# A change to a kernel

A Trainium2 kernel in raw Bass. Each change is traced through the code before it is run; then its result is given, and at the end why.

## The inputs

From the reference program:

~~~python
kernel_name = 'mk_prb_d1_jaxref_r8_79e585'
~~~

The reference program's inputs, by name, type and shape:

~~~text
L0_attn_X: float32 [2, 1024, 128]
L0_attn_Wq: float32 [16, 128, 128]
L0_attn_bq: float32 [16, 128]
L0_attn_Wk: float32 [16, 128, 128]
L0_attn_bk: float32 [16, 128]
L0_attn_Wv: float32 [16, 128, 64]
L0_attn_bv: float32 [16, 64]
L0_attn_Wo: float32 [1024, 128]
L0_attn_bo: float32 [128]
L0_attn_gamma: float32 [128]
L0_attn_beta: float32 [128]
L0_attn_lam: float32 []
L0_ffn_alpha: float32 []
L0_ffn_w_gate: float32 [128, 8]
L0_ffn_b_gate: float32 [8]
L0_ffn_W1m: float32 [128, 512]
L0_ffn_b1m: float32 [512]
L0_ffn_W2m: float32 [512, 128]
L0_ffn_b2m: float32 [128]
L0_ffn_W1e: float32 [8, 128, 512]
L0_ffn_b1e: float32 [8, 512]
L0_ffn_W2e: float32 [8, 512, 128]
L0_ffn_b2e: float32 [8, 128]
~~~

## The kernel

This version passes the check below.

~~~python
from contextlib import ExitStack
import concourse.bass as bass
from concourse import mybir
F32 = mybir.dt.float32
F32R = mybir.dt.float32r
U32 = mybir.dt.uint32
ALU = mybir.AluOpType
ACT = mybir.ActivationFunctionType
AX = mybir.AxisListType
P = 128
B, S, E = 2, 1024, 128
H, D = 16, 64
TOK = B * S
NT = TOK // P
TB = S // P
IT = B * H
STEPS = IT * TB
QB = 4
KC = S // P
HID, NEXP, TOPK = 512, 8, 2
HC = HID // P
SETS = 1 + B * TOPK
LAG = 3
BANK = 512
UNITS = B * (1 + TOPK) * HC
SET_STEPS = 3 + 2 * SETS + 4 * B
OUT_LAG = 4
SQRT_AT = 5
BODY = 2 * TB
PROJ_AT = (2, 6)
SPLIT_W_AT = 7
W_COLS = 5 * D
LN_EPS = 1e-5
OUT_SCALE = 0.2
QK_SCALE = 0.125
def build(nc, X, Wq, bq, Wk, bk, Wv, bv, Wo, bo, gamma, beta, lam,
          alpha, w_gate, b_gate, W1m, b1m, W2m, b2m, W1e, b1e, W2e, b2e, out):
    v_scratch = nc.dram_tensor("v_scratch", (NT, P, H * D), F32, kind="Internal").ap()
    gate_scratch = nc.dram_tensor("gate_scratch", (1, B * TOPK), F32, kind="Internal").ap()
    with ExitStack() as ctx:
        def sb(name, cols, dt=F32):
            return ctx.enter_context(nc.sbuf_tensor(name, [P, cols], dt))
        def sem(name):
            return ctx.enter_context(nc.semaphore(name))
        x_all = sb("x_all", NT * E)
        x3 = x_all[:, :].rearrange("p (t e) -> p t e", e=E)
        xT_hi = sb("xT_hi", TOK, F32R)
        xT_lo = sb("xT_lo", TOK, F32R)
        y_acc = sb("y_acc", NT * E)
        y3 = y_acc[:, :].rearrange("p (t e) -> p t e", e=E)
        wo_dup = sb("wo_dup", H * E)
        wo3 = wo_dup[:, :].rearrange("p (h e) -> p h e", e=E)
        work = sb("work", 4096)
        pt = sb("pt", 8192)
        q_hi, q_lo = sb("q_hi", 2 * S, F32R), sb("q_lo", 2 * S, F32R)
        qx_hi, qx_lo = sb("qx_hi", 2 * S, F32R), sb("qx_lo", 2 * S, F32R)
        k_hi, k_lo = sb("k_hi", 2 * S, F32R), sb("k_lo", 2 * S, F32R)
        v_h = sb("v_h", 2 * KC * D)
        p_mix = sb("p_mix", 4 * S)
        o_t = sb("o_t", 2 * BANK)
        ident = sb("ident", P)
        w1_raw = sb("w1_raw", SETS * HID)
        w2 = sb("w2", SETS * HC * E)
        wqk_raw = sb("wqk_raw", W_COLS)
        wqk_hi = sb("wqk_hi", W_COLS, F32R)
        wqk_lo = sb("wqk_lo", W_COLS, F32R)
        qk_bias = sb("qk_bias", 6 * H)
        bq_in, bk_in, bkx_in = (qk_bias[:, i * H:(i + 1) * H] for i in range(3))
        bias_of = qk_bias[:, 3 * H:6 * H]
        b1_col = sb("b1_col", SETS * HC)
        b2_bc = sb("b2_bc", SETS * E)
        gb_bc = sb("gb_bc", 3 * E)
        small = sb("small", 256)
        top_idx = sb("top_idx", 8, U32)
        sum_x, mean_x, var_x = (small[:, i * NT:(i + 1) * NT] for i in range(3))
        std_x, rstd_x, tmp_x = (small[:, i * NT:(i + 1) * NT] for i in range(3, 6))
        rowsum = small[:, 96:100]
        mean_tok = small[:, 100:102]
        lam_neg = small[:, 102:103]
        a_mix = small[:, 103:104]
        a_rest = small[:, 104:105]
        coef = small[:, 105:105 + SETS]
        gates = small[:, 116:120]
        logit, prob = small[0:B, 120:128], small[0:B, 128:136]
        lg_max, lg_sum = small[0:B, 136:137], small[0:B, 137:138]
        top8 = small[0:B, 138:146]
        gate_w = small[0:B, 146:148]
        bg_bc = small[0:B, 148:156]
        neg_max = small[:, 160:164]
        l_sum = small[:, 164:172]
        l1_neg = small[:, 172:176]
        l_inv = small[:, 176:176 + 32]
        wg = small[:, 208:216]
        lam_in = small[:, 216:217]
        al_in = small[:, 217:218]
        bias_now = [small[:, 236 + 3 * i:239 + 3 * i] for i in range(2)]
        zero, eighth = small[:, 242:243], small[:, 243:244]
        e2_buf = work[:, :]
        pt4 = pt[:, :].rearrange("p (n c q) -> p n c q", n=2, c=KC)
        vh4 = v_h[:, :].rearrange("p (n c d) -> p n c d", n=2, c=KC)
        bv_bc = o_t[:, :]
        wv_raw = w1_raw[:, 0:H * D]
        wv_hi, wv_lo = k_hi[:, S:S + H * D], k_lo[:, S:S + H * D]
        v_st = pt[:, :].rearrange("p (t n) -> p t n", t=TB)
        w1_hi, w1_lo = ([t[i // 2][:, i % 2 * HID:(i % 2 + 1) * HID] for i in range(SETS)]
                        for t in ((q_hi, qx_hi, k_hi), (q_lo, qx_lo, k_lo)))
        hidden = [pt[:, i * S:(i + 1) * S] for i in range(4)]
        y_sq = pt[:, 4 * S:6 * S].rearrange("p (t e) -> p t e", e=E)
        w1r3 = w1_raw[:, :].rearrange("p (s n) -> p s n", s=SETS)
        w24 = w2[:, :].rearrange("p (s c e) -> p s c e", s=SETS, c=HC)
        ps = ctx.enter_context(nc.psum_tensor("ps", [P, 8 * BANK], F32))
        slot = [ps[:, i * S:(i + 1) * S] for i in range(3)]
        pt_ps = ps[:, 6 * BANK:7 * BANK]
        o_ps = ps[:, 7 * BANK:8 * BANK]
        x_loaded = [sem(f"x_loaded{b}") for b in range(B)]
        small_loaded, bias_loaded = sem("small_loaded"), sem("bias_loaded")
        wv_loaded, wo_loaded, experts_loaded = sem("wv_loaded"), sem("wo_loaded"), sem("experts_loaded")
        id_ready, ln_step, sqrt_done = sem("id_ready"), sem("ln_step"), sem("sqrt_done")
        xn_ready, xt_ps, xt_hi, xt_lo = sem("xn_ready"), sem("xt_ps"), sem("xt_hi"), sem("xt_lo")
        wv_split, v_mm, v_evac = sem("wv_split"), sem("v_mm"), sem("v_evac")
        v_stored = [sem(f"v_stored{i}") for i in range(TB)]
        route, route_mm, route_act = sem("route"), sem("route_mm"), sem("route_act")
        gates_out, gates_in, set_step = sem("gates_out"), sem("gates_in"), sem("set_step")
        bias_table, bias_ready = sem("bias_table"), sem("bias_ready")
        w_loaded, w_split, proj_mm = sem("w_loaded"), sem("w_split"), sem("proj_mm")
        hi_done, lo_done, q_crossed = sem("hi_done"), sem("lo_done"), sem("q_crossed")
        v_loaded = [sem(f"v_loaded{i}") for i in range(2)]
        s_ready, max_done, exp_done = sem("s_ready"), sem("max_done"), sem("exp_done")
        recip_done = sem("recip_done")
        scaled, mix_done = sem("scaled"), sem("mix_done")
        pt_ready, pt_evac = sem("pt_ready"), sem("pt_evac")
        pv_done, o_evac, y_mm, y_evac = sem("pv_done"), sem("o_evac"), sem("y_mm"), sem("y_evac")
        w1_split, h_mm = sem("w1_split"), sem("h_mm")
        h_done, out_mm, f_out = sem("h_done"), sem("out_mm"), sem("f_out")
        y_started, lny, lny_sqrt = sem("y_started"), sem("lny"), sem("lny_sqrt")
        stored = sem("stored")
        def after(eng, s, count):
            if not isinstance(count, int) or count > 0:
                eng.wait_ge(s, count)
        def now(g, k, lag=0):
            return not isinstance(g, int) or 0 <= g * BODY + k - lag < STEPS
        def attention(eng, step, lag, beside=None):
            for k in range(BODY):
                step(0, k)
            with eng.Fori(1, STEPS // BODY - 1) as g:
                for k in range(BODY):
                    step(g, k)
            for k in range(BODY):
                step(STEPS // BODY - 1, k)
            for k in range(lag):
                step(STEPS // BODY, k)
                if beside:
                    beside(k)
        TILES = []
        for k in range(BODY):
            TILES += [(k, 0), (k, 1)] + [(k, "proj")] * (k % TB in PROJ_AT)
        SLOT = {tile: n % 3 for n, tile in enumerate(TILES)}
        assert len(TILES) % 3 == 0
        def slot_free(g, tile):
            n = TILES.index(tile) - 3
            g, (k, what) = (g, TILES[n]) if n >= 0 else (g - 1, TILES[n])
            if isinstance(g, int) and (g < 0 or (what == "proj" and not now(g, k, -TB))):
                return None
            if what == "proj":
                return lo_done, 2 * (2 * g + k // TB) + 3 + PROJ_AT.index(k % TB)
            return exp_done, 2 * (g * BODY + k) + what + 1
        block = ctx.enter_context(nc.Block())
        @block.sync
        def _(sp):
            xv = X.rearrange("b (t p) e -> p (b t) e", p=P)
            for b in range(B):
                sp.dma_start(x3[:, b * TB:(b + 1) * TB, :], xv[:, b * TB:(b + 1) * TB, :]).then_inc(x_loaded[b], 16)
            sp.dma_start(wv_raw.rearrange("p (h d) -> p h d", h=H), Wv.rearrange("h e d -> e h d"))\
                .then_inc(wv_loaded, 16)
            sp.dma_start(bv_bc, bv.rearrange("h d -> (h d)").partition_broadcast(P)).then_inc(bias_loaded, 16)
            for i, v in enumerate((gamma, beta, bo)):
                sp.dma_start(gb_bc[:, i * E:(i + 1) * E], v.partition_broadcast(P)).then_inc(bias_loaded, 16)
            for half in range(2):
                sp.dma_start(wo3[half * D:(half + 1) * D, :, :], Wo.rearrange("(h d) e -> d h e", d=D))\
                    .then_inc(wo_loaded, 16)
            def load_set(s_, w1, b1, w2_, b2):
                sp.dma_start(w1r3[:, s_, :], w1).then_inc(experts_loaded, 16)
                sp.dma_start(w24[:, s_, :, :], w2_.rearrange("(c p) e -> p c e", p=P)).then_inc(experts_loaded, 16)
                sp.dma_start(b1_col[:, s_ * HC:(s_ + 1) * HC], b1).then_inc(experts_loaded, 16)
                sp.dma_start(b2_bc[:, s_ * E:(s_ + 1) * E], b2.partition_broadcast(P)).then_inc(experts_loaded, 16)
            sp.wait_ge(wv_split, 2)
            load_set(0, W1m, b1m, W2m, b2m)
            def cross_q(par):
                cols = slice(par * S, (par + 1) * S)
                for part, crossed in ((q_hi, qx_hi), (q_lo, qx_lo)):
                    for half in range(2):
                        sp.dma_start(crossed[half * D:(half + 1) * D, cols].bitcast(F32),
                                     part[(1 - half) * D:(2 - half) * D, cols].bitcast(F32)).then_inc(q_crossed, 16)
            def load_v(b, h, par):
                sp.dma_start(v_h[:, par * KC * D:(par + 1) * KC * D].rearrange("p (c d) -> p c d", d=D),
                             v_scratch.rearrange("(b c) p (h d) -> b h p c d", b=B, d=D)
                             [bass.ds(b, 1), bass.ds(h, 1), :, :, :].rearrange("o u p c d -> (o u p) c d"))\
                    .then_inc(v_loaded[par], 16)
            def load_w(h):
                for col, src, cols in ((0, Wk, P), (P, Wk, D), (P + D, Wq, P)):
                    sp.dma_start(wqk_raw[:, col:col + cols],
                                 src[bass.ds(h, 1), :, 0:cols].rearrange("o e c -> (o e) c")).then_inc(w_loaded, 16)
            sp.wait_ge(lo_done, 1)
            cross_q(0)
            sp.wait_ge(w_split, 3)
            load_w(1)
            for i in range(NT):
                sp.wait_ge(v_evac, 2 * i + 2)
                sp.dma_start(v_scratch[i, :, :], v_st[:, i % TB, :]).then_inc(v_stored[i % TB], 16)
            sp.wait_ge(w_split, 6)
            load_w(2)
            sp.wait_ge(route, 14)
            sp.dma_start(gate_scratch.rearrange("o (b k) -> (o b) k", b=B), gate_w).then_inc(gates_out, 16)
            for b in range(B):
                for c in range(TOPK):
                    e = sp.value_load(top_idx[b:b + 1, c:c + 1], min_val=0, max_val=NEXP - 1)
                    load_set(1 + TOPK * b + c, W1e[bass.ds(e, 1), :, :].rearrange("o a n -> (o a) n"),
                             b1e[bass.ds(e, 1), :, :].rearrange("o p c -> (o p) c"),
                             W2e[bass.ds(e, 1), :, :].rearrange("o n e -> (o n) e"),
                             b2e[bass.ds(e, 1), :].rearrange("o n -> (o n)"))
            sp.wait_ge(gates_out, 16)
            sp.dma_start(gates, gate_scratch.rearrange("o n -> (o n)").partition_broadcast(P))\
                .then_inc(gates_in, 16)
            for v in v_stored:
                sp.wait_ge(v, 16 * B)
            load_v(0, 0, 0)
            def prepare(b, n, par):
                h, next_h = n - b * H, (n + 2) % H if isinstance(n, int) else n + 2 - b * H
                sp.wait_ge(lo_done, 2 * n + 1)
                cross_q(par)
                after(sp, pv_done, 2 * n - 2)
                load_v(b, h, par)
                if isinstance(n, int) and n + 2 >= IT:
                    return
                sp.wait_ge(w_split, 3 * n + 6)
                load_w(next_h)
            prepare(0, 1, 1)
            for b in range(B):
                with sp.Fori(b * H // 2 + (b == 0), (b + 1) * H // 2 - 1) as g:
                    for par in range(2):
                        prepare(b, 2 * g + par, par)
                for par in range(2):
                    prepare(b, (b + 1) * H - 2 + par, par)
            ov = out.rearrange("b (t p) e -> p (b t) e", p=P)
            for i in range(NT // 4):
                sp.wait_ge(f_out, i + 1)
                sp.dma_start(ov[:, 4 * i:4 * i + 4, :], y3[:, 4 * i:4 * i + 4, :]).then_inc(stored, 16)
            sp.wait_ge(stored, 16 * NT // 4)
        @block.gpsimd
        def _(pool):
            pool.memset(ident[:, :], 0.0).then_inc(id_ready, 1)
            pool.wait_ge(id_ready, 1)
            pool.affine_select(out=ident[:, :], in_=ident[:, :], compare_op=ALU.not_equal, fill=1.0,
                               base=0, pattern=[[-1, P]], channel_multiplier=1).then_inc(id_ready, 1)
            pool.dma_start(wg, w_gate).then_inc(small_loaded, 16)
            pool.dma_start(bg_bc, b_gate.partition_broadcast(B)).then_inc(small_loaded, 16)
            pool.dma_start(lam_in, lam.partition_broadcast(P)).then_inc(small_loaded, 16)
            pool.dma_start(al_in, alpha.partition_broadcast(P)).then_inc(small_loaded, 16)
            pool.memset(zero, 0.0).then_inc(id_ready, 1)
            pool.memset(eighth, QK_SCALE).then_inc(id_ready, 1)
            pool.wait_ge(wv_loaded, 16)
            pool.tensor_copy(wv_hi, wv_raw).then_inc(wv_split, 1)
            pool.wait_ge(wv_split, 1)
            pool.tensor_tensor(wv_lo, wv_raw, wv_hi.bitcast(F32), ALU.subtract).then_inc(wv_split, 1)
            def split_w(n):
                pool.wait_ge(w_loaded, 48 * (n + 1))
                pool.tensor_tensor(wqk_raw[:, 3 * D:], wqk_raw[:, 3 * D:], eighth.to_broadcast([P, P]), ALU.mult)\
                    .then_inc(w_split, 1)
                after(pool, proj_mm, 2 * n)
                pool.wait_ge(w_split, 3 * n + 1)
                pool.tensor_tensor(wqk_hi[:, :], wqk_raw[:, :], zero.to_broadcast([P, W_COLS]), ALU.subtract)\
                    .then_inc(w_split, 1)
                pool.wait_ge(w_split, 3 * n + 2)
                pool.tensor_tensor(wqk_lo[:, :], wqk_raw[:, :], wqk_hi[:, :].bitcast(F32), ALU.subtract)\
                    .then_inc(w_split, 1)
            def start_y():
                pool.wait_ge(bias_loaded, 128)
                pool.tensor_copy(y3, gb_bc[:, 2 * E:3 * E].unsqueeze(1).to_broadcast([P, NT, E]))\
                    .then_inc(y_started, 1)
            bias = b2_bc[:, :].rearrange("p (s e) -> p s e", s=SETS)
            def set_weights():
                pool.wait_ge(gates_in, 16)
                pool.tensor_scalar(coef[:, 1:SETS], gates, a_rest, None, ALU.mult).then_inc(set_step, 1)
                pool.tensor_copy(coef[:, 0:1], a_mix).then_inc(set_step, 1)
                pool.wait_ge(set_step, 2)
                pool.tensor_scalar(gb_bc[:, 0:2 * E], gb_bc[:, 0:2 * E], OUT_SCALE, None, ALU.mult)\
                    .then_inc(set_step, 1)
                pool.wait_ge(experts_loaded, 64 * SETS)
                for s_ in range(SETS):
                    pool.tensor_scalar(bias[:, s_, :], bias[:, s_, :], coef[:, s_:s_ + 1], None, ALU.mult)\
                        .then_inc(set_step, 1)
            def add_biases(b):
                done = 3 + SETS + 4 * b
                first = bias[:, 1 + TOPK * b, :]
                for v in (bias[:, 2 + TOPK * b, :], bias[:, 0, :], gb_bc[:, E:2 * E]):
                    pool.wait_ge(set_step, done)
                    pool.tensor_tensor(first, first, v, ALU.add).then_inc(set_step, 1)
                    done += 1
                pool.wait_ge(set_step, done)
                xb = x3[:, b * TB:(b + 1) * TB, :]
                pool.tensor_tensor(xb, xb, first.unsqueeze(1).to_broadcast([P, TB, E]), ALU.add)\
                    .then_inc(set_step, 1)
            def scale_w2(s_):
                part = w2[:, s_ * HC * E:(s_ + 1) * HC * E]
                pool.tensor_scalar(part, part, coef[:, s_:s_ + 1], None, ALU.mult).then_inc(set_step, 1)
            pool.wait_ge(id_ready, 4)
            split_w(0)
            start_y()
            split_w(1)
            def step(g, k):
                n, km = g * BODY + k, (k - 1) % BODY
                if now(g, k, 1):
                    e1 = p_mix[:, km % 4 * S:(km % 4 + 1) * S]
                    e2 = e2_buf[:, km % 4 * S:(km % 4 + 1) * S]
                    pool.wait_ge(recip_done, 2 * n)
                    pool.tensor_scalar(e2, e2, l_inv[:, 2 * km + 1:2 * km + 2], l1_neg[:, km % 4:km % 4 + 1],
                                       ALU.mult, ALU.mult).then_inc(scaled, 1)
                    pool.wait_ge(scaled, n)
                    pool.tensor_tensor(e1, e1, e2, ALU.add).then_inc(mix_done, 1)
                if k % TB == SPLIT_W_AT and now(g, k, -2 * TB):
                    split_w(g * 2 + k // TB + 2)
                if isinstance(g, int) and g == 0:
                    if k == 6:
                        set_weights()
                    if 7 <= k < 7 + B:
                        add_biases(k - 7)
                    if 7 + B <= k < 7 + B + SETS:
                        scale_w2(k - 7 - B)
                s_ = k - TB - 1
                if isinstance(g, int) and g == STEPS // BODY - 1 and 0 <= s_ < SETS:
                    pool.wait_ge(s_ready, 2 * TB * (IT - 1))
                    pool.tensor_tensor(w1_hi[s_], w1r3[:, s_, :], zero.to_broadcast([P, HID]), ALU.subtract)\
                        .then_inc(w1_split, 1)
                    pool.wait_ge(w1_split, 2 * s_ + 1)
                    pool.tensor_tensor(w1_lo[s_], w1r3[:, s_, :], w1_hi[s_].bitcast(F32), ALU.subtract)\
                        .then_inc(w1_split, 1)
            for n in range(STEPS + 1):
                step(n // BODY, n % BODY)
        @block.tensor
        def _(pe):
            pe.wait_ge(id_ready, 2)
            def turn_x(b):
                pe.wait_ge(xn_ready, b + 1)
                for i in range(b * TB, (b + 1) * TB):
                    mm = pe.transpose(ps[:, i * P:(i + 1) * P], p_mix[:, i * E:(i + 1) * E], ident[:, :])
                    if i % 4 == 3:
                        mm.then_inc(xt_ps, 1)
            def proj(n, w, into):
                t0 = n // H * S
                pe.wait_ge(w_split, 3 * n + 3)
                for j, (wt, a) in enumerate(((wqk_hi, xT_hi), (wqk_lo, xT_hi), (wqk_hi, xT_lo))):
                    for half in range(2):
                        col = half * D if w else 3 * D
                        mm = pe.matmul(into[:, half * BANK:(half + 1) * BANK], wt[:, col:col + P],
                                       a[:, bass.ds(t0 + half * BANK, BANK)], start=j == 0, stop=j == 2)
                mm.then_inc(proj_mm, 1)
            turn_x(0)
            pe.wait_ge(xt_lo, 2)
            proj(0, 0, slot[0])
            proj(0, 1, slot[2])
            turn_x(1)
            pe.wait_ge(wv_split, 2)
            for i in range(NT):
                for hv in range(2):
                    u = 2 * i + hv
                    bank = 4 + (u + 2) % 4
                    if u == 2:
                        pe.wait_ge(lo_done, 2)
                    if u % 8 == 0:
                        pe.wait_ge(xt_lo, i // 4 + 1)
                    if u == 10:
                        pe.wait_ge(route, 2)
                        pe.wait_ge(small_loaded, 64)
                        pe.matmul(ps[0:B, 2 * BANK:2 * BANK + NEXP], mean_tok, wg, start=True, stop=True)\
                            .then_inc(route_mm, 1)
                    after(pe, v_evac, u - 3)
                    for j, (a, w) in enumerate(((xT_hi, wv_hi), (xT_lo, wv_hi), (xT_hi, wv_lo))):
                        mm = pe.matmul(ps[:, bank * BANK:(bank + 1) * BANK], a[:, i * P:(i + 1) * P],
                                       w[:, hv * BANK:(hv + 1) * BANK], start=j == 0, stop=j == 2)
                    mm.then_inc(v_mm, 1)
            pe.wait_ge(v_evac, 2 * NT)
            def scores(g, k, s):
                tile = (k, s)
                free = slot_free(g, tile)
                if free:
                    pe.wait_ge(*free)
                q0, k0 = k // TB * S + (k % TB) * P, k // TB * S
                for t, (a, ax, b) in enumerate(((q_hi, qx_hi, k_hi), (q_lo, qx_lo, k_hi), (q_hi, qx_hi, k_lo))):
                    for half in range(2):
                        r = (s + half) % 2
                        rows = slice(r * D, (r + 1) * D)
                        mm = pe.matmul(slot[SLOT[tile]][:, half * BANK:(half + 1) * BANK],
                                       (ax if half else a)[rows, q0:q0 + P],
                                       b[rows, k0 + half * BANK:k0 + (half + 1) * BANK], start=t == 0, stop=t == 2)
                mm.then_inc(s_ready, 1)
            def turn(g, k, half):
                n = g * BODY + k - LAG
                if half == 0:
                    pe.wait_ge(mix_done, n + 1)
                after(pe, pt_evac, 2 * n + half)
                pe.nop(nofuse=True)
                rows = slice(half * D, (half + 1) * D)
                for c in range(KC):
                    col = (k - LAG) % 4 * S + c * P
                    mm = pe.transpose(pt_ps[:, c * D:(c + 1) * D], p_mix[rows, col:col + P], ident[rows, rows])
                mm.then_inc(pt_ready, 1)
            def pv(g, kb, c0):
                blk = g * (BODY // QB) + kb
                if c0 == 0:
                    pe.wait_ge(pt_evac, 2 * QB * (blk + 1))
                    after(pe, y_evac, blk)
                    if kb % 2 == 0:
                        pe.wait_ge(v_loaded[kb // 2], 16 * (g + 1))
                for c in (c0, c0 + 1):
                    half = c % 2
                    mm = pe.matmul(o_ps[half * D:(half + 1) * D, :], vh4[:, (kb // 2) % 2, c, :],
                                   pt4[:, kb % 2, c, :], start=c < 2, stop=c >= KC - 2,
                                   skip_group_check=True)
                if c0 == KC - 2:
                    mm.then_inc(pv_done, 1)
            def out_proj(g, kb):
                head = (g * 2 + kb // 2 - 1) % H
                pe.wait_ge(o_evac, g * (BODY // QB) + kb - 1)
                for t in range(QB):
                    col = (kb % 2) * BANK + t * P
                    mm = pe.matmul(o_ps[:, t * E:(t + 1) * E], o_t[:, col:col + P],
                                   wo_dup[:, bass.ds(head * E, E)], start=True, stop=True, skip_group_check=True)
                mm.then_inc(y_mm, 1)
            def step(g, k):
                kb, j = divmod(k, QB)
                if now(g, k):
                    if k % TB == 0:
                        pe.wait_ge(lo_done, 2 * (g * 2 + k // TB) + 2)
                        pe.wait_ge(q_crossed, 64 * (g * 2 + k // TB + 1))
                    scores(g, k, 0)
                    if j != 2:
                        scores(g, k, 1)
                if now(g, k, LAG):
                    turn(g, k, 0)
                if j == 2 and now(g, k):
                    scores(g, k, 1)
                back = 1 if j == 3 else 2
                if j in (3, 0) and now(g, k - j, back * QB):
                    pv(g, kb - back, 0 if j == 3 else 4)
                    pv(g, kb - back, 2 if j == 3 else 6)
                if j == 1 and now(g, k - j, 2 * QB):
                    out_proj(g, kb)
                if k % TB in PROJ_AT and now(g, k, -TB):
                    free = slot_free(g, (k, "proj"))
                    if free:
                        pe.wait_ge(*free)
                    proj(g * 2 + k // TB + 1, PROJ_AT.index(k % TB), slot[SLOT[k, "proj"]])
                if now(g, k, LAG):
                    turn(g, k, 1)
            def hidden_mm(u):
                b, i = divmod(u, (1 + TOPK) * HC)
                f, c = divmod(i, HC)
                set_ = 0 if f == 0 else TOPK * b + f
                after(pe, h_done, u - 2)
                for j, (w, a) in enumerate(((w1_hi, xT_hi), (w1_lo, xT_hi), (w1_hi, xT_lo))):
                    for half in range(2):
                        t0 = b * S + half * BANK
                        mm = pe.matmul(slot[u % 3][:, half * BANK:(half + 1) * BANK],
                                       w[set_][:, c * P:(c + 1) * P],
                                       a[:, t0:t0 + BANK], start=j == 0, stop=j == 2)
                mm.then_inc(h_mm, 1)
            def output_mm(u):
                b, i = divmod(u, (1 + TOPK) * HC)
                f, c = divmod(i, HC)
                pe.wait_ge(h_done, u + 1)
                if i == 0:
                    after(pe, f_out, 2 * b)
                for t in range(TB):
                    out_ps = ps[:, 6 * BANK + t * E:6 * BANK + (t + 1) * E]
                    mm = pe.matmul(out_ps, hidden[u % 4][:, t * P:(t + 1) * P],
                                   w24[:, 0 if f == 0 else TOPK * b + f, c, :],
                                   start=i == 0 and t % 4 == 0, stop=i == (1 + TOPK) * HC - 1,
                                   skip_group_check=True)
                mm.then_inc(out_mm, 1)
            def start_hidden(k):
                if k == 1:
                    pe.wait_ge(exp_done, 2 * STEPS)
                    pe.wait_ge(w1_split, 2 * SETS)
                if 1 <= k <= OUT_LAG:
                    hidden_mm(k - 1)
            pe.wait_ge(wo_loaded, 32)
            attention(pe, step, QB + 3, start_hidden)
            switch = UNITS // B + OUT_LAG
            for u in range(OUT_LAG, UNITS + OUT_LAG):
                if u < UNITS and u != switch + 1:
                    hidden_mm(u)
                if u == switch:
                    hidden_mm(u + 1)
                if u == OUT_LAG:
                    pe.wait_ge(y_evac, STEPS // QB)
                    pe.wait_ge(set_step, SET_STEPS)
                if u >= OUT_LAG:
                    output_mm(u - OUT_LAG)
        @block.scalar
        def _(act):
            act.dma_start(bq_in, bq).then_inc(bias_loaded, 16)
            act.dma_start(bk_in, bk).then_inc(bias_loaded, 16)
            for half in range(2):
                act.dma_start(bkx_in[half * D:(half + 1) * D, :], bk[(1 - half) * D:(2 - half) * D, :])\
                    .then_inc(bias_loaded, 16)
            for col, src, cols in ((0, Wk, P), (P, Wk, D), (P + D, Wq, P)):
                act.dma_start(wqk_raw[:, col:col + cols], src[0, :, 0:cols]).then_inc(w_loaded, 16)
            def high_x(i):
                act.wait_ge(xt_ps, i + 1)
                act.activation(xT_hi[:, i * BANK:(i + 1) * BANK], ps[:, i * BANK:(i + 1) * BANK], ACT.Copy,
                               accum_out=rowsum[:, i:i + 1]).then_inc(xt_hi, 1)
            for b in range(B):
                act.wait_ge(ln_step, 10 * b + 6)
                act.activation(std_x[:, b * TB:(b + 1) * TB], var_x[:, b * TB:(b + 1) * TB], ACT.Sqrt)\
                    .then_inc(sqrt_done, 1)
                if b == 0:
                    high_x(0)
                    high_x(1)
            act.wait_ge(bias_loaded, 128)
            bias3 = bias_of.rearrange("p (h w) -> p h w", w=3)
            act.mul(bias3[:, :, 0], bq_in, QK_SCALE).then_inc(bias_table, 1)
            act.activation(bias3[:, :, 1], bk_in, ACT.Copy).then_inc(bias_table, 1)
            act.activation(bias3[:, :, 2], bkx_in, ACT.Copy).then_inc(bias_table, 1)
            act.wait_ge(bias_table, 3)
            def next_bias(n, par):
                act.activation(bias_now[par], bias_of[:, bass.ds(n % H * 3, 3)], ACT.Copy).then_inc(bias_ready, 1)
            def high_part(n, par, w, tile):
                act.wait_ge(bias_ready, n + 1)
                act.wait_ge(proj_mm, 2 * n + 1 + w)
                if w == 0:
                    act.activation(q_hi[:, par * S:(par + 1) * S], tile, ACT.Identity, bias=bias_now[par][:, 0:1],
                                   scale=1.0).then_inc(hi_done, 1)
                else:
                    for half in range(2):
                        hi = act.activation(k_hi[:, par * S + half * BANK:par * S + (half + 1) * BANK],
                                            tile[:, half * BANK:(half + 1) * BANK], ACT.Identity,
                                            bias=bias_now[par][:, 1 + half:2 + half], scale=1.0)
                    hi.then_inc(hi_done, 1)
            next_bias(0, 0)
            high_part(0, 0, 0, slot[0])
            high_part(0, 0, 1, slot[2])
            high_x(2)
            high_x(3)
            act.wait_ge(route, 5)
            act.activation(prob, logit, ACT.Exp, bias=lg_max, scale=1.0, accum_out=lg_sum).then_inc(route_act, 1)
            def exps(g, k, s):
                n = g * BODY + k
                act.wait_ge(max_done, 2 * n + s + 1)
                if s == 0:
                    after(act, pt_ready, 2 * (n - 3))
                else:
                    after(act, mix_done, n - 3)
                m, l = (k % 2) * 2 + s, (k % 4) * 2 + s
                act.activation((p_mix, e2_buf)[s][:, k % 4 * S:(k % 4 + 1) * S], slot[SLOT[k, s]], ACT.Exp,
                               bias=neg_max[:, m:m + 1], scale=1.0, accum_out=l_sum[:, l:l + 1])\
                    .then_inc(exp_done, 1)
            def evac_pt(g, k, half):
                kb, j = divmod(k - LAG, QB)
                if half == 0 and isinstance(g, int) and g * BODY + k == LAG:
                    for v in v_stored:
                        act.wait_ge(v, 16 * B)
                if half == 0 and j == 0:
                    after(act, pv_done, g * (BODY // QB) + kb - 1)
                act.wait_ge(pt_ready, 2 * (g * BODY + k - LAG) + half + 1)
                act.activation(pt4[:, kb % 2, :, j * P + half * D:j * P + (half + 1) * D],
                               pt_ps.rearrange("p (c q) -> p c q", c=KC), ACT.Copy).then_inc(pt_evac, 1)
            def step(g, k):
                p = k - 1
                if p % TB in PROJ_AT and now(g, p, -TB):
                    high_part(g * 2 + p // TB + 1, (p // TB + 1) % 2, PROJ_AT.index(p % TB),
                              slot[SLOT[p, "proj"]])
                if now(g, k, LAG):
                    evac_pt(g, k, 0)
                if now(g, k):
                    exps(g, k, 0)
                if k % TB in PROJ_AT and now(g, k):
                    exps(g, k, 1)
                if now(g, k, LAG):
                    evac_pt(g, k, 1)
                if k % TB not in PROJ_AT and now(g, k):
                    exps(g, k, 1)
                n, par = g * 2 + k // TB + 1, (k // TB + 1) % 2
                if k % TB == 0 and now(g, k, -TB):
                    next_bias(n, par)
            def gelu(u):
                if u == SQRT_AT:
                    act.wait_ge(lny, 10)
                    act.activation(std_x, var_x, ACT.Sqrt).then_inc(lny_sqrt, 1)
                b, i = divmod(u, (1 + TOPK) * HC)
                f, c = divmod(i, HC)
                col = (0 if f == 0 else TOPK * b + f) * HC + c
                act.wait_ge(h_mm, u + 1)
                after(act, out_mm, u - 3)
                act.activation(hidden[u % 4], slot[u % 3], ACT.Gelu_apprx_tanh, bias=b1_col[:, col:col + 1],
                               scale=1.0).then_inc(h_done, 1)
            def start_gelu(k):
                if k == 2:
                    act.wait_ge(set_step, SET_STEPS)
                if 2 <= k <= 4:
                    gelu(k - 2)
            attention(act, step, QB + 3, start_gelu)
            for u in range(3, UNITS):
                gelu(u)
        @block.vector
        def _(dve):
            xn3 = p_mix[:, 0:2 * S].rearrange("p (t e) -> p t e", e=E)
            sq3 = work[:, 0:S].rearrange("p (t e) -> p t e", e=E)
            def inv_std(t, s, base):
                dve.reciprocal(rstd_x[:, t], std_x[:, t]).then_inc(s, 1)
                dve.wait_ge(s, base + 1)
                dve.tensor_tensor(tmp_x[:, t], rstd_x[:, t], rstd_x[:, t], ALU.mult).then_inc(s, 1)
                dve.wait_ge(s, base + 2)
                dve.scalar_tensor_tensor(out=tmp_x[:, t], in0=tmp_x[:, t], scalar=-0.5, in1=var_x[:, t],
                                         op0=ALU.mult, op1=ALU.mult).then_inc(s, 1)
                dve.wait_ge(s, base + 3)
                dve.scalar_tensor_tensor(out=rstd_x[:, t], in0=tmp_x[:, t], scalar=1.5, in1=rstd_x[:, t],
                                         op0=ALU.add, op1=ALU.mult).then_inc(s, 1)
            def low_x(i):
                dve.wait_ge(xt_hi, i + 1)
                dve.tensor_tensor(xT_lo[:, i * BANK:(i + 1) * BANK], ps[:, i * BANK:(i + 1) * BANK],
                                  xT_hi[:, i * BANK:(i + 1) * BANK].bitcast(F32), ALU.subtract).then_inc(xt_lo, 1)
            for b in range(B):
                t = slice(b * TB, (b + 1) * TB)
                o = 10 * b
                dve.wait_ge(x_loaded[b], 16)
                dve.tensor_reduce(sum_x[:, t], x3[:, t, :], AX.X, ALU.add).then_inc(ln_step, 1)
                dve.wait_ge(ln_step, o + 1)
                dve.tensor_scalar(mean_x[:, t], sum_x[:, t], 1.0 / E, None, ALU.mult).then_inc(ln_step, 1)
                dve.wait_ge(ln_step, o + 2)
                dve.tensor_tensor(xn3[:, t, :], x3[:, t, :],
                                  mean_x[:, t].unsqueeze(2).to_broadcast([P, TB, E]), ALU.subtract)\
                    .then_inc(ln_step, 1)
                dve.wait_ge(ln_step, o + 3)
                dve.tensor_tensor(sq3, xn3[:, t, :], xn3[:, t, :], ALU.mult).then_inc(ln_step, 1)
                dve.wait_ge(ln_step, o + 4)
                dve.tensor_reduce(sum_x[:, t], sq3, AX.X, ALU.add).then_inc(ln_step, 1)
                dve.wait_ge(ln_step, o + 5)
                dve.tensor_scalar(var_x[:, t], sum_x[:, t], 1.0 / E, LN_EPS, ALU.mult, ALU.add)\
                    .then_inc(ln_step, 1)
                if b == 1:
                    low_x(0)
                    low_x(1)
                dve.wait_ge(sqrt_done, b + 1)
                inv_std(t, ln_step, o + 6)
                dve.wait_ge(ln_step, o + 10)
                dve.tensor_tensor(xn3[:, t, :], xn3[:, t, :],
                                  rstd_x[:, t].unsqueeze(2).to_broadcast([P, TB, E]), ALU.mult)\
                    .then_inc(xn_ready, 1)
            def low_part(n, par, w, tile):
                dve.wait_ge(hi_done, 2 * n + 1 + w)
                if w == 0:
                    cols = slice(par * S, (par + 1) * S)
                    dve.scalar_tensor_tensor(out=q_lo[:, cols], in0=tile, scalar=bias_now[par][:, 0:1],
                                             in1=q_hi[:, cols].bitcast(F32), op0=ALU.add, op1=ALU.subtract)\
                        .then_inc(lo_done, 1)
                else:
                    for half in range(2):
                        cols = slice(par * S + half * BANK, par * S + (half + 1) * BANK)
                        lo = dve.scalar_tensor_tensor(out=k_lo[:, cols], in0=tile[:, half * BANK:(half + 1) * BANK],
                                                      scalar=bias_now[par][:, 1 + half:2 + half],
                                                      in1=k_hi[:, cols].bitcast(F32), op0=ALU.add, op1=ALU.subtract)
                    lo.then_inc(lo_done, 1)
            def evac_v(first, end):
                for u in range(first, end):
                    i, hv = divmod(u, 2)
                    bank = 4 + (u + 2) % 4
                    dve.wait_ge(v_mm, u + 1)
                    if hv == 0:
                        after(dve, v_stored[i % TB], 16 * (i // TB))
                    dve.tensor_tensor(v_st[:, i % TB, hv * BANK:(hv + 1) * BANK],
                                      ps[:, bank * BANK:(bank + 1) * BANK],
                                      bv_bc[:, hv * BANK:(hv + 1) * BANK], ALU.add).then_inc(v_evac, 1)
            low_part(0, 0, 0, slot[0])
            low_part(0, 0, 1, slot[2])
            low_x(2)
            low_x(3)
            dve.tensor_tensor(mean_tok, rowsum[:, 0:4:2], rowsum[:, 1:4:2], ALU.add).then_inc(route, 1)
            dve.wait_ge(route, 1)
            dve.tensor_scalar(mean_tok, mean_tok, 1.0 / S, None, ALU.mult).then_inc(route, 1)
            dve.wait_ge(bias_loaded, 128)
            evac_v(0, 8)
            dve.wait_ge(route_mm, 1)
            dve.tensor_tensor(logit, ps[0:B, 2 * BANK:2 * BANK + NEXP], bg_bc, ALU.add).then_inc(route, 1)
            dve.wait_ge(route, 3)
            dve.tensor_reduce(lg_max, logit, AX.X, ALU.max, negate=True).then_inc(route, 1)
            dve.tensor_scalar(a_mix, al_in, 0.1, 1.0, ALU.max, ALU.min).then_inc(route, 1)
            evac_v(8, 16)
            dve.wait_ge(route_act, 1)
            dve.reciprocal(lg_sum, lg_sum).then_inc(route, 1)
            dve.wait_ge(route, 6)
            dve.tensor_scalar(prob, prob, lg_sum, None, ALU.mult).then_inc(route, 1)
            dve.wait_ge(route, 7)
            dve.max(top8, prob).then_inc(route, 1)
            dve.wait_ge(route, 8)
            dve.max_index(top_idx[0:B, :], top8, prob).then_inc(route, 1)
            dve.tensor_tensor(lg_sum, top8[:, 0:1], top8[:, 1:2], ALU.add).then_inc(route, 1)
            dve.wait_ge(route, 10)
            dve.reciprocal(lg_sum, lg_sum).then_inc(route, 1)
            dve.wait_ge(route, 11)
            dve.tensor_scalar(gate_w, top8[:, 0:TOPK], lg_sum, None, ALU.mult).then_inc(route, 1)
            dve.tensor_scalar(lam_neg, lam_in, -1.0, None, ALU.mult).then_inc(route, 1)
            dve.tensor_scalar(a_rest, a_mix, -1.0, 1.0, ALU.mult, ALU.add).then_inc(route, 1)
            evac_v(16, 2 * NT)
            def row_max(g, k, s):
                m = (k % 2) * 2 + s
                dve.wait_ge(s_ready, 2 * (g * BODY + k) + s + 1)
                dve.tensor_reduce(neg_max[:, m:m + 1], slot[SLOT[k, s]], AX.X, ALU.max, negate=True)\
                    .then_inc(max_done, 1)
            def add_y(g, kb):
                if isinstance(g, int) and g == 0 and kb == 2:
                    dve.wait_ge(y_started, 1)
                dve.wait_ge(y_mm, g * (BODY // QB) + kb - 1)
                tile0 = (g * 2 + kb // 2 - 1) // H * TB + (kb % 2) * QB
                for t in range(QB):
                    tile = y_acc[:, bass.ds((tile0 + t) * E, E)]
                    r1 = (((kb - 2) * QB + t) % BODY) * 2
                    add = dve.scalar_tensor_tensor(out=tile, in0=o_ps[:, t * E:(t + 1) * E],
                                                   scalar=l_inv[:, r1:r1 + 1], in1=tile,
                                                   op0=ALU.mult, op1=ALU.add)
                add.then_inc(y_evac, 1)
            def step(g, k):
                kb, j = divmod(k, QB)
                m, km = g * BODY + k - 1, (k - 1) % BODY
                l, r, e = (km % 4) * 2, km * 2, km % 4
                def inv_sums():
                    dve.wait_ge(exp_done, 2 * m + 2)
                    after(dve, scaled, m - 3)
                    dve.reciprocal(l_inv[:, r:r + 2], l_sum[:, l:l + 2]).then_inc(recip_done, 1)
                    dve.tensor_scalar(l1_neg[:, e:e + 1], l_sum[:, l:l + 1], lam_neg, None, ALU.mult)\
                        .then_inc(recip_done, 1)
                if j == 3 and now(g, k, 1):
                    inv_sums()
                if now(g, k):
                    row_max(g, k, 0)
                if j == 2 and now(g, k, 1):
                    inv_sums()
                p = k - 1
                if p % TB in PROJ_AT and now(g, p, -TB):
                    low_part(g * 2 + p // TB + 1, (p // TB + 1) % 2, PROJ_AT.index(p % TB),
                             slot[SLOT[p, "proj"]])
                if now(g, k):
                    row_max(g, k, 1)
                if j < 2 and now(g, k, 1):
                    inv_sums()
                if j == 0 and now(g, k - j, 2 * QB):
                    dve.wait_ge(pv_done, g * (BODY // QB) + kb - 1)
                    dve.tensor_copy(o_t[:, (kb % 2) * BANK:(kb % 2 + 1) * BANK], o_ps).then_inc(o_evac, 1)
                if j == 1 and now(g, k - j, 2 * QB):
                    add_y(g, kb)
            def norm_y(part):
                half = part % 2
                tiles = slice(half * TB, (half + 1) * TB)
                yb = y3[:, tiles, :]
                def over_tokens(v):
                    return v[:, tiles].unsqueeze(2).to_broadcast([P, TB, E])
                if part in (0, 1):
                    dve.wait_ge(y_evac, STEPS // QB)
                    dve.tensor_reduce(sum_x[:, tiles], yb, AX.X, ALU.add).then_inc(lny, 1)
                    if half:
                        dve.wait_ge(lny, 2)
                        dve.tensor_scalar(mean_x, sum_x, 1.0 / E, None, ALU.mult).then_inc(lny, 1)
                elif part in (2, 3):
                    dve.wait_ge(lny, 3)
                    dve.tensor_tensor(yb, yb, over_tokens(mean_x), ALU.subtract).then_inc(lny, 1)
                elif part in (4, 5):
                    dve.wait_ge(lny, 4 + half)
                    dve.tensor_tensor(y_sq[:, tiles, :], yb, yb, ALU.mult).then_inc(lny, 1)
                elif part in (6, 7):
                    dve.wait_ge(lny, 6 + half)
                    dve.tensor_reduce(sum_x[:, tiles], y_sq[:, tiles, :], AX.X, ALU.add).then_inc(lny, 1)
                    if half:
                        dve.wait_ge(lny, 9)
                        dve.tensor_scalar(var_x, sum_x, 1.0 / E, LN_EPS, ALU.mult, ALU.add).then_inc(lny, 1)
            def finish_y(part):
                if part == 0:
                    dve.wait_ge(lny_sqrt, 1)
                    inv_std(slice(0, NT), lny, 10)
                elif part <= 3 * B:
                    b, what = divmod(part - 1, 3)
                    tiles = slice(b * TB, (b + 1) * TB)
                    yb = y3[:, tiles, :]
                    other = (rstd_x[:, tiles].unsqueeze(2).to_broadcast([P, TB, E]),
                             gb_bc[:, 0:E].unsqueeze(1).to_broadcast([P, TB, E]), x3[:, tiles, :])[what]
                    dve.wait_ge(lny, 13 + part)
                    dve.tensor_tensor(yb, yb, other, (ALU.mult, ALU.mult, ALU.add)[what]).then_inc(lny, 1)
            def sum_up(b):
                dve.wait_ge(lny, 17 + 3 * b)
                dve.wait_ge(out_mm, (b + 1) * UNITS // B)
                for quad in range(2):
                    bank = ps[:, (6 + quad) * BANK:(7 + quad) * BANK]
                    part = y_acc[:, (2 * b + quad) * BANK:(2 * b + quad + 1) * BANK]
                    dve.tensor_tensor(part, part, bank, ALU.add).then_inc(f_out, 1)
            attention(dve, step, QB + 3)
            for part in range(9):
                norm_y(part)
            for part in range(3 * B + 1):
                finish_y(part)
            for b in range(B):
                sum_up(b)
_INS = ["L0_attn_X", "L0_attn_Wq", "L0_attn_bq", "L0_attn_Wk", "L0_attn_bk", "L0_attn_Wv", "L0_attn_bv",
        "L0_attn_Wo", "L0_attn_bo", "L0_attn_gamma", "L0_attn_beta", "L0_attn_lam", "L0_ffn_alpha",
        "L0_ffn_w_gate", "L0_ffn_b_gate", "L0_ffn_W1m", "L0_ffn_b1m", "L0_ffn_W2m", "L0_ffn_b2m",
        "L0_ffn_W1e", "L0_ffn_b1e", "L0_ffn_W2e", "L0_ffn_b2e"]
def kernel(**inputs):
    import numpy as np
    import concourse.bacc as bacc
    from concourse.bass_utils import run_bass_kernel_spmd
    nc = bacc.Bacc("TRN2", target_bir_lowering=False, num_devices=1)
    arrays, args = {}, []
    for name in _INS:
        a = np.asarray(inputs[name])
        if name in ("L0_attn_bq", "L0_attn_bk"):
            a = a.T
        elif name in ("L0_ffn_b1m", "L0_ffn_b1e"):
            a = np.swapaxes(a.reshape(a.shape[:-1] + (HC, P)), -1, -2)
        a = np.ascontiguousarray(a)
        arrays[f"in_{name}"] = a
        args.append(nc.dram_tensor(f"in_{name}", a.shape, mybir.dt.from_np(a.dtype), kind="ExternalInput").ap())
    args.append(nc.dram_tensor("out", (B, S, E), F32, kind="ExternalOutput").ap())
    build(nc, *args)
    r = run_bass_kernel_spmd(nc, [arrays], core_ids=[0])
    return r.results[0]["out"]
~~~

## The check

Each version is built for the chip and then run in the instruction-level simulator with its race detector on. The run must end, and the outputs must be finite and agree with the reference within bounds. A version can fail by a data race, a semaphore race, a deadlock, NaN or inf, wrong values, a read of memory that it has not written, or a refusal by the build. The simulator fills memory that was never written with NaN and refuses most reads of bytes that still belong to an earlier tile.

## Change 1, to the kernel above

~~~diff
--- before.py
+++ after.py
@@ -1,3 +1,4 @@
+import itertools
 from contextlib import ExitStack
 import concourse.bass as bass
 from concourse import mybir
@@ -345,19 +346,22 @@
                     mm = pe.transpose(ps[:, i * P:(i + 1) * P], p_mix[:, i * E:(i + 1) * E], ident[:, :])
                     if i % 4 == 3:
                         mm.then_inc(xt_ps, 1)
-            def proj(n, w, into):
-                t0 = n // H * S
+            def proj(n, batch, w, into):
+                t0 = batch * S
                 pe.wait_ge(w_split, 3 * n + 3)
                 for j, (wt, a) in enumerate(((wqk_hi, xT_hi), (wqk_lo, xT_hi), (wqk_hi, xT_lo))):
-                    for half in range(2):
+                    for swap, half in itertools.product(range(2), range(2)):
+                        r = (half + swap) % 2
+                        rows = slice(r * D, (r + 1) * D)
                         col = half * D if w else 3 * D
-                        mm = pe.matmul(into[:, half * BANK:(half + 1) * BANK], wt[:, col:col + P],
-                                       a[:, bass.ds(t0 + half * BANK, BANK)], start=j == 0, stop=j == 2)
+                        mm = pe.matmul(into[:, half * BANK:(half + 1) * BANK], wt[rows, col:col + P],
+                                       a[rows, t0 + half * BANK:t0 + (half + 1) * BANK],
+                                       start=(j, swap) == (0, 0), stop=(j, swap) == (2, 1))
                 mm.then_inc(proj_mm, 1)
             turn_x(0)
             pe.wait_ge(xt_lo, 2)
-            proj(0, 0, slot[0])
-            proj(0, 1, slot[2])
+            proj(0, 0, 0, slot[0])
+            proj(0, 0, 1, slot[2])
             turn_x(1)
             pe.wait_ge(wv_split, 2)
             for i in range(NT):
@@ -426,7 +430,7 @@
                     mm = pe.matmul(o_ps[:, t * E:(t + 1) * E], o_t[:, col:col + P],
                                    wo_dup[:, bass.ds(head * E, E)], start=True, stop=True, skip_group_check=True)
                 mm.then_inc(y_mm, 1)
-            def step(g, k):
+            def step(g, k, batch=None):
                 kb, j = divmod(k, QB)
                 if now(g, k):
                     if k % TB == 0:
@@ -449,7 +453,7 @@
                     free = slot_free(g, (k, "proj"))
                     if free:
                         pe.wait_ge(*free)
-                    proj(g * 2 + k // TB + 1, PROJ_AT.index(k % TB), slot[SLOT[k, "proj"]])
+                    proj(g * 2 + k // TB + 1, (g * 2 + k // TB + 1) // H if batch is None else batch, PROJ_AT.index(k % TB), slot[SLOT[k, "proj"]])
                 if now(g, k, LAG):
                     turn(g, k, 1)
             def hidden_mm(u):
@@ -484,7 +488,22 @@
                 if 1 <= k <= OUT_LAG:
                     hidden_mm(k - 1)
             pe.wait_ge(wo_loaded, 32)
-            attention(pe, step, QB + 3, start_hidden)
+            mid = IT // B // 2 - 1
+            for k in range(BODY):
+                step(0, k)
+            with pe.Fori(1, mid) as g:
+                for k in range(BODY):
+                    step(g, k, 0)
+            for k in range(BODY):
+                step(mid, k)
+            with pe.Fori(mid + 1, STEPS // BODY - 1) as g:
+                for k in range(BODY):
+                    step(g, k, 1)
+            for k in range(BODY):
+                step(STEPS // BODY - 1, k)
+            for k in range(QB + 3):
+                step(STEPS // BODY, k)
+                start_hidden(k)
             switch = UNITS // B + OUT_LAG
             for u in range(OUT_LAG, UNITS + OUT_LAG):
                 if u < UNITS and u != switch + 1:
~~~

### Trace

1. The hunks, in order.
 - `import itertools` is added at module level.
 - `proj(n, batch, w, into)` takes the batch explicitly. The K=128 contraction becomes two K=64 contractions over `rows`. It touches `wqk_hi/lo`, `xT_hi/lo`, the two banks of a slot, and `proj_mm`.
 - The two prologue calls pass batch 0, into `slot[0]` and `slot[2]`.
 - PE `step(g, k, batch=None)` gains a parameter.
 - The steady-state `proj` call computes the batch when `batch is None`.
 - `attention(pe, ...)` is replaced by an inlined schedule with two `Fori` loops around `mid`.

2. Loop coverage. STEPS = 32*8 = 256 and BODY = 16, so STEPS//BODY = 16. `mid = 32 // 2 // 2 - 1` = 7. The old schedule ran g = 0, a loop over 1..14, g = 15, then seven tail steps. The end of `Fori` must be exclusive, because the passing code follows `Fori(1, 15)` with a static 15. The new one runs 0, loop 1..6, static 7, loop 8..14, static 15, then seven tail steps with `start_hidden(k)` after each. Every g occurs once and in order, so all PE increments keep their counts.

3. Is the batch right everywhere? n = 2g + k//TB + 1.
 - First trip, g = 0: n = 1, 2, and 2//16 = 0.
 - Loop 1, g = 1..6: n = 3..14, all batch 0, and 0 is passed.
 - Static g = 7: n = 15 gives 0 and n = 16 gives 1 through `// H`.
 - Loop 2, g = 8..14: n = 17..30, batch 1, and 1 is passed.
 - Static g = 15: n = 31 gives 1. The k = 10 and k = 14 projections are cut by `now(g, k, -TB)`, since 240+10+8 = 258 is not below 256.
 The conditional expression is settled in Python, so no register is tested. Columns run to 1024+1024 = 2048 = TOK. The indices close.

4. Does a static g = 7 take a wrong branch in the helpers? `now(7, k, lag)` is true for every lag used. `slot_free(7, (0,0))` steps back to g = 6, where a "proj" predecessor is still live (96+14+8 < 256) and gives the same count as the symbolic form. `scores`, `turn`, `pv` and `out_proj` use g arithmetically. For g = 7, kb = 0, `out_proj` takes head (14-1)%16 = 13. For g = 8 it is 15, then the modulus wraps. No PE branch tests for a particular middle g, so this closes.

5. Run `proj` by hand for one j. swap 0, half 0: r 0, bank 0. swap 0, half 1: r 1, bank 1. swap 1, half 0: r 1, bank 0. swap 1, half 1: r 0, bank 1. Each bank therefore receives rows 0-63 and rows 64-127 once per j. Summed over both swaps this is the full E contraction for all three hi/lo terms, so the value is the old one up to summation order.

6. Accumulation flags. `start=(j, swap) == (0, 0)` fires once in each bank: half 0 with r 0, and half 1 with r 1. `stop` fires once in each at (2, 1). The two groups sit in different banks, so neither start clears the other's bits. Outputs cover all 128 partitions, and no quadrant is left with stale bits. Accumulation closes.

7. Operand legality. `wt[rows, col:col+P]` is [64,128] F32R and `a[rows, ...]` is [64,512] F32R. Both start at partition 0 or 64, in agreement. `col` is 0 or 64 for K and 192 for Q, ending at 320 = W_COLS at most. `scores` already uses F32R operands on these row slices. Output width 512 is one bank. Legal.

8. Do two row tiles collide in one bank? The Trainium skill's PSUM page says TensorE writes from different row tiles into one bank × quadrant, overlapping in time, raise a collision, and that software must keep them apart. Within one tile, `scores` never mixes them in one bank: its r is fixed for a half. The new `proj` does, with no semaphore between, so this is the place to test.
 Order on the queue: A (r0,b0), B (r1,b1), C (r1,b0), D (r0,b1), then A' (r0,b0), B' (r1,b1). A and B may overlap, but their banks differ. C wants bank 0 after A. C shares row tile 1 with B, so it streams only after B has streamed. The skill's TensorE page states matmuls start and end in program order even across tiles, so A ends no later than B. C thus follows A. C and D overlap on banks 0 and 1.

9. Continue across j. D writes b1 after B: D starts no earlier than C, which follows B on the same rows. A' writes b0 after C: A' waits for D on row tile 0, and D ends no earlier than C. B' writes b1 after D: B' starts no earlier than A', which follows D. Every same-bank pair of different row tiles is separated by a same-row predecessor, so no overlap of streams arises. The order rests on the array's behaviour rather than on a semaphore; a detector demanding explicit synchronisation between row tiles could still object.

10. Completion and reuse. `mm.then_inc(proj_mm, 1)` sits on the last D. C of j = 2 is on the other row tile but ends no later, by the same program order of completion. ACT then reads both banks after `proj_mm`. The slot is acquired by `slot_free` before `proj`, as before. Weight rewrites by `split_w` wait `proj_mm` 2n, which covers all reads. Before proj(16) reads batch 1 columns, PE has consumed `xt_lo` 4 in the V loop (u = 24 waits 24//2//4+1 = 4).

11. Weighing. Coverage, batches, flags, counts and operands close. The riskiest new access is matmul C into the bank A wrote from another row tile, closed by `r = (half + swap) % 2`, which makes C queue behind B on its own rows. The remaining doubt is a conservative bank conflict report, which would be the first failure. The forecast is a narrow pass.

Verdict before the run: it passes the check (chance of passing: 57 in 100).

### Result

The version failed with a data race.

~~~text
PsumBankConflict: PSUM bank conflict (core 0): PE WRITE(ps) and the earlier PE WRITE(ps) both use PSUM bank 0, partitions 0-31, and nothing orders them: the earlier instruction is PE instruction #9 and engine PE is only synchronized with PE instructions through #8. PSUM collision: two Tensor Engine matmuls from different row tiles (stationary operands at SBUF partitions 0 and 64, tiling mode 64x128) write the same PSUM bank quadrant (partitions 0-127 and 0-127) without ordering. The PE array runs different row tiles of one tiling mode concurrently; on trn2 this is NRT error 1004 (PSUM_COLLISION) at 4 or more fp32 columns per matmul and silently wrong sums at 1-2 columns.
Prior Instruction I-1766 :  PE Matmult wait:S[w_split]>=3 out=[dt.float32@ps_set:[[4096, 128], [1, 512]]] in=[dt.float32r@xT_hi_set:[[2048, 64], [1, 512]], dt.float32r@wqk_hi_set+192:[[320, 64], [1, 128]]] start_tensor_calc=True stop_tensor_calc=False tile_size=(64, 128) tile_position=(0, 0) 
Current Instruction I-1768 :  PE Matmult out=[dt.float32@ps_set:[[4096, 128], [1, 512]]] in=[dt.float32r@xT_hi_set+131072:[[2048, 64], [1, 512]], dt.float32r@wqk_hi_set+20672:[[320, 64], [1, 128]]] start_tensor_calc=False stop_tensor_calc=False tile_size=(64, 128) tile_position=(64, 0) 
~~~

## Trying a fix

Step 8 named the pair, and step 9 its missing semaphore: instruction #9 (I-1766, row tile 0) and I-1768 (row tile 64) both write bank 0, partitions 0-31, unordered; `swap` set it off. Swapping once per projection, after a completion wait, orders both banks and keeps the K=64 pairs.

~~~diff
--- before.py
+++ after.py
@@ -125,4 +125,5 @@
         bias_table, bias_ready = sem("bias_table"), sem("bias_ready")
         w_loaded, w_split, proj_mm = sem("w_loaded"), sem("w_split"), sem("proj_mm")
+        proj_half = sem("proj_half")
         hi_done, lo_done, q_crossed = sem("hi_done"), sem("lo_done"), sem("q_crossed")
         v_loaded = [sem(f"v_loaded{i}") for i in range(2)]
@@ -350,6 +351,9 @@
                 t0 = batch * S
                 pe.wait_ge(w_split, 3 * n + 3)
-                for j, (wt, a) in enumerate(((wqk_hi, xT_hi), (wqk_lo, xT_hi), (wqk_hi, xT_lo))):
-                    for swap, half in itertools.product(range(2), range(2)):
+                terms = ((wqk_hi, xT_hi), (wqk_lo, xT_hi), (wqk_hi, xT_lo))
+                for swap in range(2):
+                    if swap == 1:
+                        pe.wait_ge(proj_half, 2 * n + w + 1)
+                    for (j, (wt, a)), half in itertools.product(enumerate(terms), range(2)):
                         r = (half + swap) % 2
                         rows = slice(r * D, (r + 1) * D)
@@ -358,5 +362,5 @@
                                        a[rows, t0 + half * BANK:t0 + (half + 1) * BANK],
                                        start=(j, swap) == (0, 0), stop=(j, swap) == (2, 1))
-                mm.then_inc(proj_mm, 1)
+                    mm.then_inc((proj_half, proj_mm)[swap], 1)
             turn_x(0)
             pe.wait_ge(xt_lo, 2)
~~~

Within each phase a bank sees one row tile. The sixth matmul's increment covers the phase, since matmuls complete in order, and PE waits before exchanging rows. Calls run as (n, 0), (n, 1), so the awaited count is 2n + w + 1; `proj_mm` still rises once per call. Start and stop fire once per bank. Remaining risks are the group check across row tiles, a symbolic wait count and untried code in the split loops; none appears likely to fail. Chance of passing: 85 in 100.

The patched version passed the check.

The pass confirms that waiting on `proj_half` before swap 1 removes the conflict, and that the count 2n + w + 1 is reached in both `Fori` loops; the patched version was not run on a chip. The patch cures the fault and keeps the K = 64 pairs and the split loops. It gives up any overlap of the two swaps, since PE issues nothing between them. The other printed row-tile changes need no mending.

## Why change 1 failed

The deciding rule is on the Trainium skill's PSUM page: different row tiles may not write one bank at the same time, and software must synchronize them. Queue order is not that synchronization. Before the change, `proj` used the unsliced K = 128 operands, a single row tile. On a chip the skill page reports measured errors for such writes, so harm is to be expected; this exact interleaving was not run.

The trace in hindsight. Steps 8 and 9 reached the right place and the right rule, then closed it wrongly: "C thus follows A" and "no overlap of streams arises". They took in-order start and end, plus sharing rows with B, as proof that A's PSUM writes end before C's begin. But the skill's TensorE page says the drain of one matmul overlaps the fill of the next. The failing `proj` has no wait between swap 0 and swap 1, while `scores` keeps r fixed for each half of a tile; that contrast settles it before a run. Step 9 even noted that a detector could object. Step 11 repeated the error: it called the access closed by `r = (half + swap) % 2`, but queueing C behind B on the same rows does not order C after A. Steps 2, 3 and 6 hold, on the `Fori` coverage, the batches and the flags.

To carry over. Where TensorE writes from different row tiles of one tiling mode reach the same PSUM bank and quadrant, whether or not they accumulate, check that the later one is ordered after the earlier one's completion by a semaphore wait, directly or through other waits, or by an explicit drain; program order on TensorE does not replace it.
